# A change to a kernel

A Trainium2 kernel in raw Bass. Each change is traced through the code before it is run; then its result is given, and at the end why.

## The inputs

The reference program's inputs, by name, type and shape:

~~~text
x: float32 [128, 128, 256]
ctx_1024: float32 [128, 128, 256]
mask_1x1xSxS2_ik0: int32 [1, 1, 128, 128]
g_xattn: float32 [1]
g_ffn: float32 [1]
L0_xattn_Wv: float32 [256, 256]
L0_xattn_bv: float32 [256]
L0_xattn_Wk: float32 [256, 256]
L0_xattn_bk: float32 [256]
L0_xattn_Wq: float32 [256, 256]
L0_xattn_bq: float32 [256]
L0_xattn_Wo: float32 [256, 256]
L0_xattn_bo: float32 [256]
L0_ffn_weight: float32 [256, 256]
L0_ffn_aux_weight1: float32 [256, 256]
L0_ffn_aux_weight2: float32 [256, 256]
L0_ffn_bias: float32 [256]
~~~

## The kernel

This version passes the check below. Parts that the changes do not touch are left out, as marked.

~~~python
from contextlib import ExitStack
import concourse.bass as bass
from concourse import mybir
F32 = mybir.dt.float32
F32R = mybir.dt.float32r
BF16 = mybir.dt.bfloat16
I32 = mybir.dt.int32
ACT = mybir.ActivationFunctionType
ALU = mybir.AluOpType
AX = mybir.AxisListType
P = 128
E = 256
KT = E // P
H = 16
D = E // H
G = 4
ROWS = 2 * D
SLOTS = H // G
PAIR = 2
TOK = PAIR * P
X_RING = 8
Y_RING = 4
V_RING = 3
EPS = 1e-5
FAR = 2.0 ** 100
def gated_xattn_block(nc, x, ctx, mask, g_xattn, g_ffn, Wv, bv, Wk, bk, Wq, bq, Wo, bo,
                      W1, W2, W3, b_ffn, out):
    NP = x.shape[0] // PAIR
    NB = NP * PAIR
    LAST = NP + 5
    x_v = x.rearrange("(p b) s e -> s p b e", b=PAIR)
    ctx_v = ctx.rearrange("(p b) s e -> s p b e", b=PAIR)
    out_v = out.rearrange("(p b) s e -> s p b e", b=PAIR)
    with ExitStack() as stack:
        def sb(name, shape, dt=F32):
            return stack.enter_context(nc.sbuf_tensor(name, shape, dt))
        def psum(name, shape):
            return stack.enter_context(nc.psum_tensor(name, shape, F32))
        def sem(name):
            return stack.enter_context(nc.semaphore(name))
# ... lines 41 to 47 left out
        wq_s, wk_s, wv_s, wo_s, wf_s = (sb(n, [P, 2, KT, E], F32R) for n in ("wq_s", "wk_s", "wv_s", "wo_s", "wf_s"))
# ... lines 49 to 53 left out
        bo_raw, bo_wide, bf_wide = sb("bo_raw", [1, E]), sb("bo_wide", [P, E]), sb("bf_wide", [P, E])
        ones_row = sb("ones_row", [1, P])
        c_eps, c_minus_half = sb("c_eps", [P, 2 * PAIR]), sb("c_minus_half", [P, 2 * PAIR])
        gates, tgates = sb("gates", [P, 2]), sb("tgates", [P, 2])
        x_in = [sb(f"x_in{i}", [P, PAIR, E]) for i in range(X_RING)]
        ctx_in = [sb(f"ctx_in{i}", [P, PAIR, E]) for i in range(2)]
        xn, yn = sb("xn", [P, PAIR, E]), sb("yn", [P, PAIR, E])
        xT, cT, yT, aT = (sb(n, [P, 2, KT, TOK], F32R) for n in ("xT", "cT", "yT", "aT"))
# ... lines 62 to 67 left out
        a_rows, den_wide, a_norm = (sb(n, [P, KT * TOK]) for n in ("a_rows", "den_wide", "a_norm"))
        den, den_r = sb("den", [P, 32]), sb("den_r", [P, 32])
        y = [sb(f"y{i}", [P, PAIR, E]) for i in range(Y_RING)]
        th = sb("th", [P, PAIR, E])
        stat6 = sb("stat6", [P, 2, PAIR, 6])
        stat2 = [sb(f"stat2{i}", [P, 2, PAIR, 2]) for i in range(2)]
        ln_t = sb("ln_t", [P, 5, 2 * PAIR])
        wT_s, w23_s, w123_s, wo_g = y[1], y[2], y[3], yn
        scratch_a = nc.dram_tensor("scratch_a", [2, P, KT * TOK], F32, kind="Internal").ap()
        scratch_r = nc.dram_tensor("scratch_r", [2 * G, KT * TOK], F32, kind="Internal").ap()
        ps_s = psum("ps_s", [P, G, SLOTS, P])
        ps_x = psum("ps_x", [P, SLOTS, P])
        ps_m = [psum(f"ps_m{i}", [P, 512]) for i in range(3)]
        BANK = {"xT": 0, "k": 0, "cT": 1, "q": 1, "v": 1, "yT": 0, "o": 2, "f": 2}
        def bank(name, p):
            return ps_m[2 if p == 0 and name in ("xT", "v") else BANK[name]]
        x_landed = [sem(f"x_landed{i}") for i in range(X_RING)]
        ctx_landed = [sem(f"ctx_landed{i}") for i in range(2)]
        y_stored = [sem(f"y_stored{i}") for i in range(Y_RING)]
        wk_landed, wq_landed, wv_landed, qk_bias_landed, mask_landed, gates_landed = (sem(n) for n in (
            "wk_landed", "wq_landed", "wv_landed", "qk_bias_landed", "mask_landed", "gates_landed"))
        ffn_landed, out_landed, bf_landed = sem("ffn_landed"), sem("out_landed"), sem("bf_landed")
        sa_landed, a_landed, den_landed, r_landed, wide_landed = (sem(n) for n in (
            "sa_landed", "a_landed", "den_landed", "r_landed", "wide_landed"))
# ... lines 92 to 102 left out
             "k_ready", "q_done", "q_ready", "v_done", "v_ready", "o_done", "y_ready", "f_done", "f_kept", "f_biased", "th_ready",
             "th_gated", "res_ready", "stat1_ready", "stat2_ready", "recip_ready", "a_norm_ready", "aT_high", "aT_ready",
             "x_biased"))
        xn_ready, yn_ready = sem("xn_ready"), sem("yn_ready")
        (s_done, max_ready, max_turned, q_ready2, t_done, t_masked, probs_ready, pv_done, a_ready) = (sem(n) for n in (
            "s_done", "max_ready", "max_turned", "q_ready2", "t_done", "t_masked", "probs_ready", "pv_done", "a_ready"))
        ln_step, dve_step = sem("ln_step"), sem("dve_step")
        IDENT = 2
        RSTD = 8
        block = stack.enter_context(nc.Block())
        def wait(eng, semaphore, value):
            if value > 0:
                eng.wait_ge(semaphore, value)
        def is_pair(p):
            return 0 <= p < NP
        def is_batch(i):
            return 0 <= i < NB
        def flat(a):
            return a.rearrange("p a b -> p (a b)")
        def heads_of(slot):
            return [(j, (slot // 2) * 2 * G + 2 * j + slot % 2) for j in range(G)]
        @block.sync
        def _(sp):
            def load_weight(dst, src, landed):
                sp.dma_start(dst[:], src.rearrange("(k p) n -> p k n", p=P)).then_inc(landed, 16)
            def load_column(dst, src, landed):
                sp.dma_start(dst[:], src.rearrange("(k p) -> p k", p=P), allow_slow_non_contiguous=True).then_inc(landed, 16)
            def load_x(p):
                wait(sp, y_ready, p - X_RING + 1)
                sp.dma_start(x_in[p % X_RING][:], x_v[:, p]).then_inc(x_landed[p % X_RING], 16)
            def load_ctx(p):
                wait(sp, cT_done, p - 1)
                sp.dma_start(ctx_in[p % 2][:], ctx_v[:, p]).then_inc(ctx_landed[p % 2], 16)
            def load_first():
                load_x(0)
# ... lines 138 to 153 left out
            def load_later():
                for dst, src in ((w2_s, W2), (w3_s, W3), (w1_s, W1)):
                    load_weight(dst, src, ffn_landed)
                for m in range(KT):
                    for a in range(2):
                        sp.dma_start(wo_raw[a * 64:(a + 1) * 64, m, :], wo_rows(Wo, m)[a]).then_inc(out_landed, 16)
                        sp.dma_start(bv_c[a * 64:(a + 1) * 64, m:m + 1],
                                     bv.rearrange("(m j a d) -> m a j d", m=KT, a=2, d=D)[m, a].unsqueeze(2),
                                     allow_slow_non_contiguous=True).then_inc(out_landed, 16)
                sp.dma_start(bo_raw[:], bo.rearrange("(a n) -> a n", a=1)).then_inc(out_landed, 16)
                sp.dma_start(bf_wide[:], b_ffn.rearrange("(a n) -> a n", a=1).to_broadcast([P, E])).then_inc(bf_landed, 16)
                load_ctx(2)
                load_x(3)
            def write_reciprocals(p):
                sp.wait_ge(recip_ready, p + 1)
                wait(sp, wide_landed, 16 * p)
                sp.dma_start(scratch_r, den_r[:]).then_inc(r_landed, 16)
            def read_wide(p):
                sp.wait_ge(r_landed, 16 * (p + 1))
                wait(sp, a_norm_ready, p)
                sp.dma_start(den_wide[:], scratch_r.unsqueeze(1).to_broadcast([2 * G, D, KT * TOK])).then_inc(wide_landed, 16)
            def write_a(p):
                sp.wait_ge(a_ready, 2 * p + 2)
                wait(sp, a_landed, 16 * p)
                wait(sp, den_landed, 16 * p)
                sp.dma_start(scratch_a.rearrange("a r c -> r a c"),
                             a_den[p % 2][:].rearrange("p a m n q -> p a (m n q)")).then_inc(sa_landed, 16)
            def read_den(p):
                sp.wait_ge(sa_landed, 16 * (p + 1))
                wait(sp, recip_ready, p)
                rows = scratch_a.rearrange("a (j r) c -> (a j) r c", j=G)
                sp.dma_start(den[:], rows[:, D, :]).then_inc(den_landed, 16)
            def read_a(p):
                wait(sp, a_norm_ready, p)
                rows = scratch_a.rearrange("a (j r) c -> (a j) r c", j=G)
                sp.dma_start(a_rows[:], rows[:, 0:D, :]).then_inc(a_landed, 16)
            def store(p):
                sp.wait_ge(res_ready, p + 1)
                sp.dma_start(out_v[:, p], y[p % Y_RING][:]).then_inc(y_stored[p % Y_RING], 16)
            load_first()
            load_later()
            for t in range(LAST + 2):
                if is_pair(t - 7):
                    store(t - 7)
                if t > 0 and is_pair(t + 2):
                    load_ctx(t + 2)
                if is_pair(t - 2):
                    write_a(t - 2)
                    read_den(t - 2)
                    read_a(t - 2)
                if is_pair(t + 4):
                    load_x(t + 4)
                if is_pair(t - 2):
                    write_reciprocals(t - 2)
                    read_wide(t - 2)
            for i in range(Y_RING):
                sp.wait_ge(y_stored[i], 16 * (NP // Y_RING))
        @block.gpsimd
        def _(pool):
            for tile, value in ((c_eps, EPS), (c_minus_half, -0.5)):
                nc.gpsimd.memset(tile[:], value)
            nc.gpsimd.memset(ident[:], 0.0).then_inc(consts_ready, 1)
            pool.wait_ge(consts_ready, 1)
            nc.gpsimd.affine_select(out=ident[:], in_=ident[:], compare_op=ALU.not_equal, fill=1.0, base=0,
                                    pattern=[[-1, P]], channel_multiplier=1).then_inc(consts_ready, 1)
            def rstd(run):
                vp, r, a, b, nm = (ln_t[:, j, :] for j in range(5))
                moments = stat2[run % 2][:].rearrange("p a b z -> p (a b) z")
                mean, var = moments[:, :, 0], moments[:, :, 1]
                nc.gpsimd.tensor_tensor(vp, var, c_eps[:], ALU.add).then_inc(ln_step, 1)
                pool.wait_ge(ln_step, RSTD * run + 1)
                nc.gpsimd.tensor_tensor(r, vp, c_minus_half[:], ALU.pow).then_inc(ln_step, 1)
                pool.wait_ge(ln_step, RSTD * run + 2)
                nc.gpsimd.tensor_tensor(a, r, r, ALU.mult).then_inc(ln_step, 1)
                pool.wait_ge(ln_step, RSTD * run + 3)
                nc.gpsimd.tensor_tensor(b, a, vp, ALU.mult).then_inc(ln_step, 1)
                pool.wait_ge(ln_step, RSTD * run + 4)
                nc.gpsimd.tensor_scalar(a, b, -0.5, 1.5, ALU.mult, ALU.add).then_inc(ln_step, 1)
                pool.wait_ge(ln_step, RSTD * run + 5)
                nc.gpsimd.tensor_tensor(r, r, a, ALU.mult).then_inc(ln_step, 1)
                pool.wait_ge(ln_step, RSTD * run + 6)
                nc.gpsimd.tensor_tensor(a, mean, r, ALU.mult).then_inc(ln_step, 1)
                pool.wait_ge(ln_step, RSTD * run + 7)
                nc.gpsimd.tensor_scalar(nm, a, -1.0, None, ALU.mult).then_inc(ln_step, 1)
                pool.wait_ge(ln_step, RSTD * run + 8)
# ... lines 239 to 243 left out
            def normalise_x(p):
                wait(pool, xT_done, p)
                pool.wait_ge(x_landed[p % X_RING], 16 * (p // X_RING + 1))
                normalise(0, xn, x_in[p % X_RING], xn_ready)
            def normalise_y(p):
                wait(pool, yT_done, p)
                pool.wait_ge(y_ready, p + 1)
                normalise(1, yn, y[p % Y_RING], yn_ready)
            def add_out_bias(p):
                if p == 0:
                    pool.wait_ge(bo_ready, 1)
                pool.wait_ge(xn_ready, PAIR * (p + 1))
                tile = x_in[p % X_RING][:]
                nc.gpsimd.tensor_tensor(tile, tile, bo_wide[:].unsqueeze(1).to_broadcast([P, PAIR, E]), ALU.add).then_inc(x_biased, 1)
            def divide_a(p):
                pool.wait_ge(a_landed, 16 * (p + 1))
                pool.wait_ge(wide_landed, 16 * (p + 1))
                wait(pool, aT_ready, p)
                nc.gpsimd.tensor_tensor(a_norm[:], a_rows[:], den_wide[:], ALU.mult).then_inc(a_norm_ready, 1)
            def low_of_a(p):
                pool.wait_ge(aT_high, p + 1)
                wait(pool, o_done, p)
                nc.gpsimd.tensor_tensor(flat(aT[:, 1]), a_norm[:], flat(aT[:, 0]), ALU.subtract).then_inc(aT_ready, 1)
            def add_ffn_bias(p):
                if p == 0:
                    pool.wait_ge(bf_landed, 16)
                pool.wait_ge(f_kept, p + 1)
                nc.gpsimd.tensor_tensor(th[:], th[:], bf_wide[:].unsqueeze(1).to_broadcast([P, PAIR, E]), ALU.add).then_inc(f_biased, 1)
            def finish(p):
                pool.wait_ge(th_ready, p + 1)
                nc.gpsimd.tensor_scalar(flat(th[:]), flat(th[:]), tgates[:, 1:2], None, ALU.mult).then_inc(th_gated, 1)
                pool.wait_ge(th_gated, p + 1)
                tile = flat(y[p % Y_RING][:])
                nc.gpsimd.tensor_tensor(tile, tile, flat(th[:]), ALU.add).then_inc(res_ready, 1)
            for i in range(2):
                nc.gpsimd.memset(neg_max[i][:], 0.0).then_inc(zeros_ready, 1)
            pool.wait_ge(stat1_ready, 1)
            rstd(0)
            normalise_x(0)
            nc.gpsimd.memset(ones_row[:], 1.0).then_inc(ones_ready, 1)
            nc.gpsimd.memset(v_ones[0][:].rearrange("p a b c -> p (a b c)"), 1.0).then_inc(ones_ready, 1)
            pool.wait_ge(stat1_ready, 2)
            rstd(1)
            normalise_x(1)
            for i in range(1, V_RING):
                nc.gpsimd.memset(v_ones[i][:].rearrange("p a b c -> p (a b c)"), 1.0).then_inc(ones_ready, 1)
            for t in range(LAST + 1):
                if is_pair(t - 6):
                    add_ffn_bias(t - 6)
                    finish(t - 6)
                if is_pair(t - 3):
                    divide_a(t - 3)
                if is_pair(t - 2):
                    add_out_bias(t - 2)
                if is_pair(t + 2) or is_pair(t - 4):
                    if is_pair(t + 2):
                        pool.wait_ge(stat1_ready, t + 3)
                    if is_pair(t - 4):
                        pool.wait_ge(stat2_ready, t - 3)
                    rstd(t + 2)
                if is_pair(t + 2):
                    normalise_x(t + 2)
                if is_pair(t - 4):
                    normalise_y(t - 4)
                if is_pair(t - 3):
                    low_of_a(t - 3)
        @block.tensor
        def _(pe):
            PARTS = ((0, 0), (0, 1), (1, 0))
            TERMS = [(k, a, b) for k in range(KT) for a, b in PARTS]
            def transposes(dst, src):
                for k in range(KT):
                    for b in range(PAIR):
                        last = nc.tensor.transpose(dst[:, k * TOK + b * P:k * TOK + (b + 1) * P], src[:, b, k * P:(k + 1) * P], ident[:])
                return last
            def project_T(dst, w, src):
# ... lines 320 to 323 left out
                return last
            def project(dst, src, w):
                for i in range(PAIR):
                    for n, (k, a, b) in enumerate(TERMS):
                        last = nc.tensor.matmul(dst[:, i * E:(i + 1) * E], src[:, a, k, i * P:(i + 1) * P], w[:, b, k, :],
                                                start=(n == 0), stop=(n == len(TERMS) - 1))
                return last
            def turn_ctx(p):
                if p == 1:
                    pe.wait_ge(q_ready, 1)
                if p > 1:
                    pe.wait_ge(v_ready, p)
                pe.wait_ge(ctx_landed[p % 2], 16 * (p // 2 + 1))
                transposes(bank("cT", p), ctx_in[p % 2]).then_inc(cT_done, 1)
            def turn_x(p):
                wait(pe, k_ready, p)
                pe.wait_ge(xn_ready, PAIR * (p + 1))
                transposes(bank("xT", p), xn).then_inc(xT_done, 1)
            def turn_y(p):
                if p + 6 < NP:
                    pe.wait_ge(xT_ready, p + 7)
                else:
                    pe.wait_ge(k_ready, NP)
                pe.wait_ge(yn_ready, PAIR * (p + 1))
                transposes(bank("yT", p), yn).then_inc(yT_done, 1)
            def make_k(p):
                if p == 0:
                    pe.wait_ge(wk_ready, 1)
                if p > 0:
                    pe.wait_ge(xT_ready, p + 1)
                wait(pe, yT_ready, p - 5)
                pe.wait_ge(cT_ready, p + 1)
                project_T(bank("k", p), wk_s, cT).then_inc(k_done, 1)
            def make_q(p):
                if p == 0:
                    pe.wait_ge(wq_ready, 1)
                pe.wait_ge(cT_ready, p + 1)
                pe.wait_ge(xT_ready, p + 1)
                project_T(bank("q", p), wq_s, xT).then_inc(q_done, 1)
            def make_v(p):
                if p == 0:
                    pe.wait_ge(wv_ready, 1)
                    pe.wait_ge(xT_ready, 1)
                if p > 0:
                    pe.wait_ge(q_ready, p + 1)
                project(bank("v", p), cT, wv_s).then_inc(v_done, 1)
            def make_o(p):
                if p == 0:
                    pe.wait_ge(wo_ready, 1)
                wait(pe, f_kept, p - 1)
                pe.wait_ge(aT_ready, p + 1)
                project(bank("o", p), aT, wo_s).then_inc(o_done, 1)
            def make_f(p):
                if p == 0:
                    pe.wait_ge(wf_ready, 1)
                pe.wait_ge(y_ready, min(p + 2, NP))
                pe.wait_ge(yT_ready, p + 1)
                project(bank("f", p), yT, wf_s).then_inc(f_done, 1)
            def scores(i):
                p, n = i // 2, i % 2
                pe.wait_ge(k_ready, p + 1)
                pe.wait_ge(q_ready, p + 1)
                wait(pe, t_masked, i - 1)
                for s in range(SLOTS):
                    for j in range(G):
                        rows = slice(j * ROWS, (j + 1) * ROWS)
                        nc.tensor.matmul(ps_s[:, j, s, :], q_aug[p % 2][rows, n, s, :], k_aug[p % 2][rows, n, s, :],
                                         start=(s == 0), stop=False, tile_position=(j * ROWS, 0), skip_group_check=True)
                for r in range(G):
                    rows = slice(r * ROWS, (r + 1) * ROWS)
                    for c in range(G):
                        last = nc.tensor.matmul(ps_s[c * ROWS:(c + 1) * ROWS, r], ident_4[rows, :],
                                                far_4[rows, c, :].unsqueeze(1).to_broadcast([ROWS, SLOTS, P]), start=False, stop=True,
                                                tile_position=(r * ROWS, c * ROWS), skip_group_check=True)
                last.then_inc(s_done, 1)
            def turn_max(i):
                pe.wait_ge(max_ready, i + 1)
                wait(pe, a_ready, i - 2)
                for a in range(2):
                    last = nc.tensor.transpose(ps_x[:, a, :], neg_max[i % 2][:, a * D:a * D + P], ident[:])
                last.then_inc(max_turned, 1)
            def scores_T(i):
                p, n = i // 2, i % 2
                pe.wait_ge(q_ready2, i + 1)
                pe.wait_ge(max_ready, min(i + 2, NB))
                for s in range(SLOTS):
                    for j in range(G):
                        rows = slice(j * ROWS, (j + 1) * ROWS)
                        last = nc.tensor.matmul(ps_s[:, j, s, :], k_aug[p % 2][rows, n, s, :], q_aug[p % 2][rows, n, s, :],
                                                start=True, stop=True, tile_position=(j * ROWS, 0))
                last.then_inc(t_done, 1)
            def weigh_values(i):
                p, n = i // 2, i % 2
                pe.wait_ge(v_ready, p + 1)
                pe.wait_ge(probs_ready, i + 1)
                pe.wait_ge(q_ready2, min(i + 3, NB))
                wait(pe, a_ready, i)
                for s in range(SLOTS):
                    for j, h in heads_of(s):
                        last = nc.tensor.matmul(ps_x[j * ROWS:(j + 1) * ROWS, s, :], v_ones[p % V_RING][:, n, h, :],
                                                probs[i % 2][:, j, s, :], start=True, stop=True, tile_position=(0, j * ROWS))
                last.then_inc(pv_done, 1)
            def turn_weight(w):
                for k in range(KT):
                    for j in range(KT):
                        last = nc.tensor.transpose(ps_m[2][:, j * E + k * P:j * E + (k + 1) * P], w[:, k, j * P:(j + 1) * P], ident[:])
                last.then_inc(product_done, 1)
            def multiply(w_T, rhs):
                for m in range(KT):
# ... lines 433 to 436 left out
            def product(stage):
# ... lines 438 to 450 left out
                if stage == 4:
# ... lines 452 to 457 left out
                    for k in range(KT):
                        last = nc.tensor.matmul(o, bv_wide[:, k, :], wo_raw[:, k, :], start=False, stop=(k == KT - 1))
                    last.then_inc(bias_done, 1)
            pe.wait_ge(consts_ready, IDENT)
            turn_ctx(0)
            make_k(0)
            turn_x(0)
            make_q(0)
            pe.wait_ge(far_ready, 1)
            nc.tensor.transpose(ps_x[:, 0, :], far[:], ident[:]).then_inc(far_turned, 1)
            make_v(0)
            pe.wait_ge(farT_ready, 1)
            for t in range(LAST + 1):
                for half in range(2):
                    i = 2 * t + half
                    if is_batch(i - 1):
                        turn_max(i - 1)
                    if is_batch(i):
                        scores(i)
                    if is_batch(i - 3):
                        weigh_values(i - 3)
                    if half == 0:
                        if is_pair(t - 4):
                            make_o(t - 4)
                        if is_pair(t - 5):
                            turn_y(t - 5)
                        if t == 0:
                            turn_ctx(1)
# ... lines 486 to 497 left out
                            turn_ctx(t + 2)
                        if is_pair(t - 5):
                            make_f(t - 5)
                        if is_pair(t + 2):
                            turn_x(t + 2)
                    product(i)
        @block.scalar
        def _(act):
            def high(dst, src, done, count, ready):
                act.wait_ge(done, count)
                nc.scalar.activation(flat(dst[:, 0]), src, ACT.Copy).then_inc(ready, 1)
            def high_of_ctx(p):
                wait(act, k_done, p)
                wait(act, v_done, p)
                high(cT, bank("cT", p)[:], cT_done, p + 1, cT_high)
            def high_of_x(p):
                wait(act, q_done, p)
                high(xT, bank("xT", p)[:], xT_done, p + 1, xT_high)
            def high_of_y(p):
                wait(act, f_done, p)
                high(yT, bank("yT", p)[:], yT_done, p + 1, yT_high)
            def high_of_a(p):
                wait(act, o_done, p)
                high(aT, a_norm[:], a_norm_ready, p + 1, aT_high)
            def spread(dst, src, scale, bias, ready):
                for m in range(KT):
                    for a in range(2):
                        last = nc.scalar.activation(dst[:, :, 2 * m + a, :], src[:, m * TOK:(m + 1) * TOK].rearrange("p (n q) -> p n q", q=P),
                                                    ACT.Identity, bias=bias[:, m, a:a + 1], scale=scale[:, a:a + 1])
                last.then_inc(ready, 1)
            def spread_k(p):
                act.wait_ge(k_done, p + 1)
                wait(act, t_done, 2 * (p - 1))
                spread(k_aug[p % 2], bank("k", p), parity, k_bias, k_ready)
            def spread_q(p):
                act.wait_ge(q_done, p + 1)
                wait(act, t_done, 2 * (p - 1))
                spread(q_aug[p % 2], bank("q", p), q_scale, q_bias, q_ready)
            def keep_v(p):
                if p < V_RING:
                    act.wait_ge(ones_ready, p + 2)
                act.wait_ge(v_done, p + 1)
                wait(act, pv_done, 2 * (p - V_RING + 1))
                nc.scalar.activation(v_ones[p % V_RING][:].rearrange("p n h c -> p (n h) c")[:, :, 0:D],
                                     bank("v", p)[:].rearrange("p (g d) -> p g d", d=D), ACT.Copy).then_inc(v_ready, 1)
            def exponents(i):
                act.wait_ge(t_masked, i + 1)
                tile = probs[i % 2][:].rearrange("p j s q -> p (j s q)")
                nc.scalar.activation(tile, tile, ACT.Exp).then_inc(probs_ready, 1)
            def keep_a(i):
                p, n = i // 2, i % 2
                act.wait_ge(pv_done, i + 1)
                wait(act, sa_landed, 16 * (p - 1))
                nc.scalar.activation(a_den[p % 2][:, :, :, n, :].rearrange("p a m q -> p m a q"),
                                     ps_x[:].rearrange("p (m a) q -> p m a q", a=2), ACT.Copy).then_inc(a_ready, 1)
            def keep_f(p):
                act.wait_ge(f_done, p + 1)
                wait(act, res_ready, p)
                nc.scalar.activation(flat(th[:]), bank("f", p)[:], ACT.Copy).then_inc(f_kept, 1)
            def tanh(p):
                act.wait_ge(f_biased, p + 1)
                nc.scalar.activation(flat(th[:]), flat(th[:]), ACT.Tanh).then_inc(th_ready, 1)
            def split(dst, src, landed):
                act.wait_ge(landed, 16)
                nc.scalar.activation(flat(dst[:, 0]), flat(src[:]), ACT.Copy).then_inc(w_high, 1)
            high_of_ctx(0)
            split(wk_s, wk_raw, wk_landed)
            split(wq_s, wq_raw, wq_landed)
            split(wv_s, wv_raw, wv_landed)
            high_of_x(0)
            act.wait_ge(biases_ready, 1)
            spread_k(0)
            spread_q(0)
            keep_v(0)
            act.wait_ge(gates_landed, 16 * 2)
            nc.scalar.activation(tgates[:], gates[:], ACT.Tanh).then_inc(gates_ready, 1)
            for t in range(LAST + 1):
                if is_batch(2 * t - 2):
                    exponents(2 * t - 2)
                if is_batch(2 * t - 3):
                    keep_a(2 * t - 3)
                if is_pair(t - 6):
                    tanh(t - 6)
# ... lines 581 to 588 left out
                    exponents(2 * t - 1)
                if is_pair(t + 1):
                    spread_k(t + 1)
                    keep_v(t + 1)
                if is_batch(2 * t - 2):
                    keep_a(2 * t - 2)
                if is_pair(t - 3):
                    high_of_a(t - 3)
                if is_pair(t + 2):
                    high_of_ctx(t + 2)
                if is_pair(t - 5):
                    keep_f(t - 5)
                if is_pair(t + 2):
                    high_of_x(t + 2)
                if t == 2:
                    act.wait_ge(out_weight, 1)
                    for dst, src in ((wo_s, wo_g), (wf_s, w123_s)):
                        nc.scalar.activation(flat(dst[:, 0]), flat(src[:]), ACT.Copy).then_inc(out_high, 1)
        @block.vector
        def _(dve):
            def setup_spreads():
                dve.wait_ge(consts_ready, IDENT)
                nc.vector.tensor_reduce(parity[:], ident[:].rearrange("p (j a d) -> p a j d", j=G, a=2), AX.XY, ALU.add)
                columns = ident[:].rearrange("p (j c) -> p c j", j=G)
                nc.vector.tensor_reduce(ident_sum[:], columns, AX.X, ALU.add)
                for m in range(KT):
                    for a in range(2):
                        last = nc.vector.tensor_reduce(one_row[:, m, a:a + 1], columns[:, 2 * m + a + D * (1 - a), :], AX.X, ALU.add)
                last.then_inc(spreads_ready, 1)
            def setup_biases():
                dve.wait_ge(spreads_ready, 1)
                nc.vector.tensor_copy(ident_4[:], ident_sum[:])
                dve.wait_ge(qk_bias_landed, 16 * 2)
                nc.vector.tensor_scalar(q_scale[:], parity[:], float(D) ** -0.5, None, ALU.mult).then_inc(scales_ready, 1)
                wide = [P, KT, 2]
                nc.vector.tensor_tensor(k_bias[:], bk_c[:].unsqueeze(2).to_broadcast(wide), parity[:].unsqueeze(1).to_broadcast(wide),
# ... lines 625 to 629 left out
            def rest(dst, src, high, count, ready):
                dve.wait_ge(high, count)
                nc.vector.tensor_tensor(flat(dst[:, 1]), flat(src[:]), flat(dst[:, 0]), ALU.subtract).then_inc(ready, 1)
            def setup_mask():
                dve.wait_ge(mask_landed, 16 * (1 + G))
                nc.vector.tensor_scalar(far_4[:].rearrange("p c k -> p (c k)"), mask_4[:].rearrange("p c k -> p (c k)"), 0, -FAR,
                                        ALU.is_equal, ALU.mult)
                nc.vector.tensor_scalar(far[:], mask_i[:], 0, -FAR, ALU.is_equal, ALU.mult).then_inc(far_ready, 1)
            def keep_far():
                dve.wait_ge(far_turned, 1)
                nc.vector.tensor_copy(far_T[:], ps_x[:, 0, :]).then_inc(farT_ready, 1)
            def keep_product(stage):
# ... lines 642 to 645 left out
                if stage == 0:
                    dve.wait_ge(out_landed, 16 * (4 * KT + 1))
                    nc.vector.tensor_copy(bv_wide[:], bv_c[:].unsqueeze(2).to_broadcast([P, KT, P])).then_inc(bv_ready, 1)
                if stage == 3:
                    dve.wait_ge(gates_ready, 1)
                    nc.vector.tensor_scalar(flat(wo_g[:]), flat(wo_raw[:]), tgates[:, 0:1], None, ALU.mult).then_inc(out_weight, 1)
                if stage == 4:
                    dve.wait_ge(bias_done, 1)
                    nc.vector.tensor_scalar(bo_wide[:], ps_m[2][:, 0:E], tgates[:, 0:1], None, ALU.mult).then_inc(bo_ready, 1)
            def low(dst, src, high_ready, count, ready):
                dve.wait_ge(high_ready, count)
                nc.vector.tensor_tensor(flat(dst[:, 1]), src, flat(dst[:, 0]), ALU.subtract).then_inc(ready, 1)
            def low_of_ctx(p):
                low(cT, bank("cT", p)[:], cT_high, p + 1, cT_ready)
            def low_of_x(p):
                low(xT, bank("xT", p)[:], xT_high, p + 1, xT_ready)
            def low_of_y(p):
                low(yT, bank("yT", p)[:], yT_high, p + 1, yT_ready)
            steps = [0]
            def moments(which, src, dst, ready):
                for i in range(PAIR):
                    last = nc.vector.bn_stats(stat6[:, which, i, :], src[:, i, :])
                last.then_inc(dve_step, 1)
                steps[0] += 1
                dve.wait_ge(dve_step, steps[0])
                for i in range(PAIR):
                    last = nc.vector.bn_aggr(dst[:, which, i, :], stat6[:, which, i, :])
                last.then_inc(ready, 1)
            def moments_of_x(p):
                dve.wait_ge(x_landed[p % X_RING], 16 * (p // X_RING + 1))
                wait(dve, ln_step, RSTD * (p - 1))
                moments(0, x_in[p % X_RING], stat2[p % 2], stat1_ready)
            def maxima(i):
# ... lines 679 to 682 left out
            def append_max(i):
                dve.wait_ge(max_turned, i + 1)
                q = q_aug[i // 2 % 2][:, i % 2].rearrange("p (m a) q -> p m (a q)", a=2)
                rows = ps_x[:, 0:2, :].rearrange("p a q -> p (a q)").unsqueeze(1).to_broadcast([P, KT, 2 * P])
                nc.vector.tensor_tensor(q, q, rows, ALU.add).then_inc(q_ready2, 1)
            def mask_transposed(i):
                dve.wait_ge(t_done, i + 1)
                wait(dve, pv_done, i - 1)
                nc.vector.tensor_tensor(probs[i % 2][:].rearrange("p j s q -> p (j s) q"),
                                        ps_s[:].rearrange("p j s q -> p (j s) q"),
                                        far_T[:].unsqueeze(1).to_broadcast([P, G * SLOTS, P]), ALU.add).then_inc(t_masked, 1)
            def add_residual(p):
                dve.wait_ge(o_done, p + 1)
                dve.wait_ge(x_biased, p + 1)
                wait(dve, y_stored[p % Y_RING], 16 * (p // Y_RING))
                nc.vector.tensor_tensor(flat(y[p % Y_RING][:]), bank("o", p)[:], flat(x_in[p % X_RING][:]), ALU.add).then_inc(y_ready, 1)
            def moments_of_y(p):
                dve.wait_ge(y_ready, p + 1)
                dve.wait_ge(ln_step, RSTD * (p + 5))
                moments(1, y[p % Y_RING], stat2[p % 2], stat2_ready)
            def reciprocals(p):
                dve.wait_ge(den_landed, 16 * (p + 1))
                wait(dve, r_landed, 16 * p)
                nc.vector.reciprocal(den_r[:], den[:]).then_inc(recip_ready, 1)
            for i in range(2):
                nc.vector.memset(stat2[i][:].rearrange("p a b c -> p (a b c)"), 1.0)
            setup_spreads()
            moments_of_x(0)
            setup_biases()
            low_of_ctx(0)
            rest(wk_s, wk_raw, w_high, 1, wk_ready)
            rest(wq_s, wq_raw, w_high, 2, wq_ready)
            rest(wv_s, wv_raw, w_high, 3, wv_ready)
            moments_of_x(1)
            low_of_x(0)
            setup_mask()
            keep_far()
            dve.wait_ge(zeros_ready, 2)
            for t in range(LAST + 1):
                if is_batch(2 * t - 1):
                    append_max(2 * t - 1)
                if t == 0:
                    moments_of_x(2)
                if t > 0 and is_pair(t + 1):
                    low_of_ctx(t + 1)
# ... lines 728 to 750 left out
                if is_batch(2 * t):
                    mask_transposed(2 * t)
                keep_product(2 * t + 1)
                if t == 2:
                    rest(wo_s, wo_g, out_high, 1, wo_ready)
                    rest(wf_s, w123_s, out_high, 2, wf_ready)
_INS = ["x", "ctx_1024", "mask_1x1xSxS2_ik0", "g_xattn", "g_ffn", "L0_xattn_Wv", "L0_xattn_bv", "L0_xattn_Wk",
        "L0_xattn_bk", "L0_xattn_Wq", "L0_xattn_bq", "L0_xattn_Wo", "L0_xattn_bo", "L0_ffn_weight",
        "L0_ffn_aux_weight1", "L0_ffn_aux_weight2", "L0_ffn_bias"]
def kernel(**inputs):
    import numpy as np
    import concourse.bacc as bacc
    from concourse.bass_utils import run_bass_kernel_spmd
    nc = bacc.Bacc("TRN2", target_bir_lowering=False, num_devices=1)
    arrays, args = {}, []
    for name in _INS:
        a = np.ascontiguousarray(inputs[name])
        arrays[f"in_{name}"] = a
        args.append(nc.dram_tensor(f"in_{name}", a.shape, mybir.dt.from_np(a.dtype), kind="ExternalInput").ap())
    shape = np.shape(inputs["x"])
    args.append(nc.dram_tensor("out_0", shape, F32, kind="ExternalOutput").ap())
# ... lines 772 to 775 left out
~~~

## The check

Each version is built for the chip and then run in the instruction-level simulator with its race detector on. The run must end, and the outputs must be finite and agree with the reference within bounds. A version can fail by a data race, a semaphore race, a deadlock, NaN or inf, wrong values, a read of memory that it has not written, or a refusal by the build. The simulator fills memory that was never written with NaN and refuses most reads of bytes that still belong to an earlier tile. The race detector takes semaphore waits and drains, with what follows from them, as order. Queue order serves between TensorE's matmuls and transposes, except in the row-tile case below; on another engine it does not order a compute instruction's write after an earlier compute instruction's read, whatever the distance. It also counts as data races, when nothing orders them, two engines on one PSUM bank and 32-partition quadrant, reads included; two matmuls from different row tiles of one tiling mode into one bank and quadrant; and two Pool instructions in which different Q7 cores both read or both write the same 16 partitions, the cores being counted from each operand's start partition. A wait on an engine's compute instruction covers its earlier compute instructions. Most reads of SBUF or PSUM bytes last written under another tensor's name are refused, padding included.

## Change 1, to the kernel above

~~~diff
--- before.py
+++ after.py
@@ -27,7 +27,7 @@
                       W1, W2, W3, b_ffn, out):
     NP = x.shape[0] // PAIR
     NB = NP * PAIR
-    LAST = NP + 5
+    END = NP - 6
     x_v = x.rearrange("(p b) s e -> s p b e", b=PAIR)
     ctx_v = ctx.rearrange("(p b) s e -> s p b e", b=PAIR)
     out_v = out.rearrange("(p b) s e -> s p b e", b=PAIR)
@@ -72,6 +72,7 @@
         stat6 = sb("stat6", [P, 2, PAIR, 6])
         stat2 = [sb(f"stat2{i}", [P, 2, PAIR, 2]) for i in range(2)]
         ln_t = sb("ln_t", [P, 5, 2 * PAIR])
+        ln_v = sb("ln_v", [P, 5, PAIR])
         wT_s, w23_s, w123_s, wo_g = y[1], y[2], y[3], yn
         scratch_a = nc.dram_tensor("scratch_a", [2, P, KT * TOK], F32, kind="Internal").ap()
         scratch_r = nc.dram_tensor("scratch_r", [2 * G, KT * TOK], F32, kind="Internal").ap()
@@ -80,7 +81,11 @@
         ps_m = [psum(f"ps_m{i}", [P, 512]) for i in range(3)]
         BANK = {"xT": 0, "k": 0, "cT": 1, "q": 1, "v": 1, "yT": 0, "o": 2, "f": 2}
         def bank(name, p):
-            return ps_m[2 if p == 0 and name in ("xT", "v") else BANK[name]]
+            if p == 0 and name in ("xT", "v"):
+                return ps_m[2]
+            if p >= NP - 3 and name == "o" or p == NP - 1 and name == "yT":
+                return ps_m[1]
+            return ps_m[0 if p == NP - 1 and name == "f" else BANK[name]]
         x_landed = [sem(f"x_landed{i}") for i in range(X_RING)]
         ctx_landed = [sem(f"ctx_landed{i}") for i in range(2)]
         y_stored = [sem(f"y_stored{i}") for i in range(Y_RING)]
@@ -106,7 +111,7 @@
         xn_ready, yn_ready = sem("xn_ready"), sem("yn_ready")
         (s_done, max_ready, max_turned, q_ready2, t_done, t_masked, probs_ready, pv_done, a_ready) = (sem(n) for n in (
             "s_done", "max_ready", "max_turned", "q_ready2", "t_done", "t_masked", "probs_ready", "pv_done", "a_ready"))
-        ln_step, dve_step = sem("ln_step"), sem("dve_step")
+        ln_step, ln_v_step, dve_step = sem("ln_step"), sem("ln_v_step"), sem("dve_step")
         IDENT = 2
         RSTD = 8
         block = stack.enter_context(nc.Block())
@@ -117,6 +122,12 @@
             return 0 <= p < NP
         def is_batch(i):
             return 0 <= i < NB
+        def yn_of(p):
+            return ctx_in[0] if p == NP - 1 else yn
+        def yT_of(p):
+            return xT if p == NP - 1 else yT
+        def th_of(p):
+            return xn if p == NP - 1 else th
         def flat(a):
             return a.rearrange("p a b -> p (a b)")
         def heads_of(slot):
@@ -192,7 +203,7 @@
                 sp.dma_start(out_v[:, p], y[p % Y_RING][:]).then_inc(y_stored[p % Y_RING], 16)
             load_first()
             load_later()
-            for t in range(LAST + 2):
+            for t in range(NP):
                 if is_pair(t - 7):
                     store(t - 7)
                 if t > 0 and is_pair(t + 2):
@@ -206,6 +217,24 @@
                 if is_pair(t - 2):
                     write_reciprocals(t - 2)
                     read_wide(t - 2)
+            y3, y2, y1, last = NP - 4, NP - 3, NP - 2, NP - 1
+            store(NP - 7)
+            write_a(y1)
+            read_den(y1)
+            read_a(y1)
+            write_reciprocals(y1)
+            store(NP - 6)
+            read_wide(y1)
+            write_a(last)
+            read_den(last)
+            write_reciprocals(last)
+            read_a(last)
+            read_wide(last)
+            store(NP - 5)
+            store(y3)
+            store(y2)
+            store(y1)
+            store(last)
             for i in range(Y_RING):
                 sp.wait_ge(y_stored[i], 16 * (NP // Y_RING))
         @block.gpsimd
@@ -287,7 +316,7 @@
             normalise_x(1)
             for i in range(1, V_RING):
                 nc.gpsimd.memset(v_ones[i][:].rearrange("p a b c -> p (a b c)"), 1.0).then_inc(ones_ready, 1)
-            for t in range(LAST + 1):
+            for t in range(NP):
                 if is_pair(t - 6):
                     add_ffn_bias(t - 6)
                     finish(t - 6)
@@ -295,18 +324,26 @@
                     divide_a(t - 3)
                 if is_pair(t - 2):
                     add_out_bias(t - 2)
-                if is_pair(t + 2) or is_pair(t - 4):
-                    if is_pair(t + 2):
-                        pool.wait_ge(stat1_ready, t + 3)
-                    if is_pair(t - 4):
-                        pool.wait_ge(stat2_ready, t - 3)
-                    rstd(t + 2)
+                if t == NP - 1:
+                    add_out_bias(t - 1)
+                    add_out_bias(t)
+                if is_pair(t + 2):
+                    pool.wait_ge(stat1_ready, t + 3)
+                if is_pair(t - 4):
+                    pool.wait_ge(stat2_ready, t - 3)
+                rstd(t + 2)
                 if is_pair(t + 2):
                     normalise_x(t + 2)
                 if is_pair(t - 4):
                     normalise_y(t - 4)
                 if is_pair(t - 3):
                     low_of_a(t - 3)
+            for p in range(NP - 4, NP - 1):
+                pool.wait_ge(stat2_ready, p + 1)
+                rstd(p + 6)
+                normalise_y(p)
+            pool.wait_ge(ln_v_step, 1)
+            nc.gpsimd.tensor_tensor(ln_v[:, 1, :], ln_v[:, 0, :], c_minus_half[:, 0:PAIR], ALU.pow).then_inc(ln_v_step, 1)
         @block.tensor
         def _(pe):
             PARTS = ((0, 0), (0, 1), (1, 0))
@@ -344,8 +381,9 @@
                     pe.wait_ge(xT_ready, p + 7)
                 else:
                     pe.wait_ge(k_ready, NP)
+                wait(pe, yT_ready, p if p < NP - 1 else 0)
                 pe.wait_ge(yn_ready, PAIR * (p + 1))
-                transposes(bank("yT", p), yn).then_inc(yT_done, 1)
+                transposes(bank("yT", p), yn_of(p)).then_inc(yT_done, 1)
             def make_k(p):
                 if p == 0:
                     pe.wait_ge(wk_ready, 1)
@@ -370,15 +408,22 @@
             def make_o(p):
                 if p == 0:
                     pe.wait_ge(wo_ready, 1)
-                wait(pe, f_kept, p - 1)
+                if p < NP - 3:
+                    wait(pe, f_kept, p - 1)
+                else:
+                    pe.wait_ge(v_ready, NP)
+                    pe.wait_ge(y_ready, p)
                 pe.wait_ge(aT_ready, p + 1)
                 project(bank("o", p), aT, wo_s).then_inc(o_done, 1)
             def make_f(p):
                 if p == 0:
                     pe.wait_ge(wf_ready, 1)
-                pe.wait_ge(y_ready, min(p + 2, NP))
+                if p < NP - 4:
+                    pe.wait_ge(y_ready, p + 2)
+                elif p < NP - 1:
+                    pe.wait_ge(f_biased, p)
                 pe.wait_ge(yT_ready, p + 1)
-                project(bank("f", p), yT, wf_s).then_inc(f_done, 1)
+                project(bank("f", p), yT_of(p), wf_s).then_inc(f_done, 1)
             def scores(i):
                 p, n = i // 2, i % 2
                 pe.wait_ge(k_ready, p + 1)
@@ -398,7 +443,7 @@
                 last.then_inc(s_done, 1)
             def turn_max(i):
                 pe.wait_ge(max_ready, i + 1)
-                wait(pe, a_ready, i - 2)
+                wait(pe, a_ready, i - 2 if i < NB - 1 else i - 1)
                 for a in range(2):
                     last = nc.tensor.transpose(ps_x[:, a, :], neg_max[i % 2][:, a * D:a * D + P], ident[:])
                 last.then_inc(max_turned, 1)
@@ -416,7 +461,7 @@
                 p, n = i // 2, i % 2
                 pe.wait_ge(v_ready, p + 1)
                 pe.wait_ge(probs_ready, i + 1)
-                pe.wait_ge(q_ready2, min(i + 3, NB))
+                pe.wait_ge(q_ready2, i + 3 if i < NB - 3 else min(i + 2, NB))
                 wait(pe, a_ready, i)
                 for s in range(SLOTS):
                     for j, h in heads_of(s):
@@ -467,7 +512,7 @@
             nc.tensor.transpose(ps_x[:, 0, :], far[:], ident[:]).then_inc(far_turned, 1)
             make_v(0)
             pe.wait_ge(farT_ready, 1)
-            for t in range(LAST + 1):
+            for t in range(NP):
                 for half in range(2):
                     i = 2 * t + half
                     if is_batch(i - 1):
@@ -476,6 +521,8 @@
                         scores(i)
                     if is_batch(i - 3):
                         weigh_values(i - 3)
+                    if i == NB - 1:
+                        weigh_values(i - 2)
                     if half == 0:
                         if is_pair(t - 4):
                             make_o(t - 4)
@@ -501,6 +548,25 @@
                         if is_pair(t + 2):
                             turn_x(t + 2)
                     product(i)
+            y4, y3, y2, y1, last = (NP - n for n in range(5, 0, -1))
+            turn_max(NB - 1)
+            scores_T(NB - 1)
+            weigh_values(NB - 2)
+            make_o(y3)
+            turn_y(y4)
+            weigh_values(NB - 1)
+            make_o(y2)
+            make_f(y4)
+            turn_y(y3)
+            make_o(y1)
+            make_f(y3)
+            turn_y(y2)
+            make_f(y2)
+            make_o(last)
+            turn_y(y1)
+            make_f(y1)
+            turn_y(last)
+            make_f(last)
         @block.scalar
         def _(act):
             def high(dst, src, done, count, ready):
@@ -514,8 +580,8 @@
                 wait(act, q_done, p)
                 high(xT, bank("xT", p)[:], xT_done, p + 1, xT_high)
             def high_of_y(p):
-                wait(act, f_done, p)
-                high(yT, bank("yT", p)[:], yT_done, p + 1, yT_high)
+                wait(act, f_done, p if p < NP - 1 else 0)
+                high(yT_of(p), bank("yT", p)[:], yT_done, p + 1, yT_high)
             def high_of_a(p):
                 wait(act, o_done, p)
                 high(aT, a_norm[:], a_norm_ready, p + 1, aT_high)
@@ -556,7 +622,7 @@
                 nc.scalar.activation(flat(th[:]), bank("f", p)[:], ACT.Copy).then_inc(f_kept, 1)
             def tanh(p):
                 act.wait_ge(f_biased, p + 1)
-                nc.scalar.activation(flat(th[:]), flat(th[:]), ACT.Tanh).then_inc(th_ready, 1)
+                nc.scalar.activation(flat(th_of(p)[:]), flat(th_of(p)[:]), ACT.Tanh).then_inc(th_ready, 1)
             def split(dst, src, landed):
                 act.wait_ge(landed, 16)
                 nc.scalar.activation(flat(dst[:, 0]), flat(src[:]), ACT.Copy).then_inc(w_high, 1)
@@ -571,7 +637,7 @@
             keep_v(0)
             act.wait_ge(gates_landed, 16 * 2)
             nc.scalar.activation(tgates[:], gates[:], ACT.Tanh).then_inc(gates_ready, 1)
-            for t in range(LAST + 1):
+            for t in range(NP):
                 if is_batch(2 * t - 2):
                     exponents(2 * t - 2)
                 if is_batch(2 * t - 3):
@@ -592,11 +658,13 @@
                     keep_v(t + 1)
                 if is_batch(2 * t - 2):
                     keep_a(2 * t - 2)
+                if t == NP - 1:
+                    keep_a(2 * t - 1)
                 if is_pair(t - 3):
                     high_of_a(t - 3)
                 if is_pair(t + 2):
                     high_of_ctx(t + 2)
-                if is_pair(t - 5):
+                if is_pair(t - 5) and t - 5 < END:
                     keep_f(t - 5)
                 if is_pair(t + 2):
                     high_of_x(t + 2)
@@ -604,6 +672,25 @@
                     act.wait_ge(out_weight, 1)
                     for dst, src in ((wo_s, wo_g), (wf_s, w123_s)):
                         nc.scalar.activation(flat(dst[:, 0]), flat(src[:]), ACT.Copy).then_inc(out_high, 1)
+            y4, y3, y2, y1, last = (NP - n for n in range(5, 0, -1))
+            exponents(NB - 2)
+            tanh(END)
+            keep_a(NB - 2)
+            exponents(NB - 1)
+            high_of_a(y2)
+            high_of_y(y4)
+            keep_a(NB - 1)
+            high_of_a(y1)
+            high_of_y(y3)
+            tanh(y4)
+            tanh(y3)
+            high_of_y(y2)
+            high_of_a(last)
+            tanh(y2)
+            high_of_y(y1)
+            tanh(y1)
+            high_of_y(last)
+            tanh(last)
         @block.vector
         def _(dve):
             def setup_spreads():
@@ -660,7 +747,7 @@
             def low_of_x(p):
                 low(xT, bank("xT", p)[:], xT_high, p + 1, xT_ready)
             def low_of_y(p):
-                low(yT, bank("yT", p)[:], yT_high, p + 1, yT_ready)
+                low(yT_of(p), bank("yT", p)[:], yT_high, p + 1, yT_ready)
             steps = [0]
             def moments(which, src, dst, ready):
                 for i in range(PAIR):
@@ -704,6 +791,46 @@
                 dve.wait_ge(den_landed, 16 * (p + 1))
                 wait(dve, r_landed, 16 * p)
                 nc.vector.reciprocal(den_r[:], den[:]).then_inc(recip_ready, 1)
+            def divide_last_a(p):
+                dve.wait_ge(a_landed, 16 * (p + 1))
+                dve.wait_ge(wide_landed, 16 * (p + 1))
+                dve.wait_ge(aT_ready, p)
+                nc.vector.tensor_tensor(a_norm[:], a_rows[:], den_wide[:], ALU.mult).then_inc(a_norm_ready, 1)
+            def low_of_last_a(p):
+                low(aT, a_norm[:], aT_high, p + 1, aT_ready)
+            def bias_f(p):
+                if p == END:
+                    dve.wait_ge(res_ready, p)
+                dve.wait_ge(f_done, p + 1)
+                if END < p < NP - 1:
+                    dve.wait_ge(res_ready, p)
+                nc.vector.tensor_tensor(flat(th_of(p)[:]).rearrange("p (a b) -> p a b", a=PAIR), bank("f", p)[:].rearrange("p (a b) -> p a b", a=PAIR),
+                                        bf_wide[:].unsqueeze(1).to_broadcast([P, PAIR, E]), ALU.add).then_inc(f_biased, 1)
+            def finish_last(p):
+                dve.wait_ge(th_ready, p + 1)
+                tile = flat(y[p % Y_RING][:])
+                nc.vector.scalar_tensor_tensor(tile, flat(th_of(p)[:]), tgates[:, 1:2], tile, ALU.mult, ALU.add).then_inc(res_ready, 1)
+            def normalise_last_y(p):
+                dve.wait_ge(stat2_ready, p + 1)
+                vp, r, a, b, nm = (ln_v[:, j, :] for j in range(5))
+                mean, var = stat2[p % 2][:, 1, :, 0], stat2[p % 2][:, 1, :, 1]
+                nc.vector.tensor_tensor(vp, var, c_eps[:, 0:PAIR], ALU.add).then_inc(ln_v_step, 1)
+                dve.wait_ge(ln_v_step, 2)
+                nc.vector.tensor_tensor(a, r, r, ALU.mult).then_inc(ln_v_step, 1)
+                dve.wait_ge(ln_v_step, 3)
+                nc.vector.tensor_tensor(b, a, vp, ALU.mult).then_inc(ln_v_step, 1)
+                dve.wait_ge(ln_v_step, 4)
+                nc.vector.tensor_scalar(a, b, -0.5, 1.5, ALU.mult, ALU.add).then_inc(ln_v_step, 1)
+                dve.wait_ge(ln_v_step, 5)
+                nc.vector.tensor_tensor(r, r, a, ALU.mult).then_inc(ln_v_step, 1)
+                dve.wait_ge(ln_v_step, 6)
+                nc.vector.tensor_tensor(a, mean, r, ALU.mult).then_inc(ln_v_step, 1)
+                dve.wait_ge(ln_v_step, 7)
+                nc.vector.tensor_scalar(nm, a, -1.0, None, ALU.mult).then_inc(ln_v_step, 1)
+                dve.wait_ge(ln_v_step, 8)
+                for i in range(PAIR):
+                    nc.vector.tensor_scalar(yn_of(p)[:, i, :], y[p % Y_RING][:, i, :], r[:, i:i + 1], nm[:, i:i + 1],
+                                            ALU.mult, ALU.add).then_inc(yn_ready, 1)
             for i in range(2):
                 nc.vector.memset(stat2[i][:].rearrange("p a b c -> p (a b c)"), 1.0)
             setup_spreads()
@@ -718,7 +845,7 @@
             setup_mask()
             keep_far()
             dve.wait_ge(zeros_ready, 2)
-            for t in range(LAST + 1):
+            for t in range(NP):
                 if is_batch(2 * t - 1):
                     append_max(2 * t - 1)
                 if t == 0:
@@ -754,6 +881,43 @@
                 if t == 2:
                     rest(wo_s, wo_g, out_high, 1, wo_ready)
                     rest(wf_s, w123_s, out_high, 2, wf_ready)
+            y4, y3, y2, y1, last = (NP - n for n in range(5, 0, -1))
+            append_max(NB - 1)
+            bias_f(END)
+            mask_transposed(NB - 1)
+            divide_last_a(y2)
+            reciprocals(y1)
+            add_residual(y3)
+            moments_of_y(y3)
+            low_of_last_a(y2)
+            finish_last(END)
+            low_of_y(y4)
+            divide_last_a(y1)
+            add_residual(y2)
+            moments_of_y(y2)
+            low_of_last_a(y1)
+            bias_f(y4)
+            reciprocals(last)
+            low_of_y(y3)
+            finish_last(y4)
+            add_residual(y1)
+            moments_of_y(y1)
+            bias_f(y3)
+            low_of_y(y2)
+            divide_last_a(last)
+            finish_last(y3)
+            bias_f(y2)
+            low_of_last_a(last)
+            add_residual(last)
+            moments_of_y(last)
+            normalise_last_y(last)
+            low_of_y(y1)
+            finish_last(y2)
+            bias_f(y1)
+            low_of_y(last)
+            finish_last(y1)
+            bias_f(last)
+            finish_last(last)
 _INS = ["x", "ctx_1024", "mask_1x1xSxS2_ik0", "g_xattn", "g_ffn", "L0_xattn_Wv", "L0_xattn_bv", "L0_xattn_Wk",
         "L0_xattn_bk", "L0_xattn_Wq", "L0_xattn_bq", "L0_xattn_Wo", "L0_xattn_bo", "L0_ffn_weight",
         "L0_ffn_aux_weight1", "L0_ffn_aux_weight2", "L0_ffn_bias"]
~~~

### Trace

1. Diff, in order.
- `LAST` becomes `END = NP - 6`.
- New SBUF tile `ln_v` (`[P, 5, 2]` fp32, 40 bytes a partition).
- `bank()` moves late "o" and last "yT" to `ps_m[1]`, and last "f" to `ps_m[0]`.
- New semaphore `ln_v_step`; aliases `yn_of`, `yT_of`, `th_of` (`ctx_in[0]`, `xT`, `xn` for the last pair).
- SP loop stops at NP, then a straight tail of stores and round trips.
- Pool loop stops at NP; `add_out_bias` for the last two pairs moves up; tail of `rstd`/`normalise_y` and one `pow`.
- PE: `turn_y`, `make_o`, `make_f`, `turn_max` and `weigh_values` waits change; one early `weigh_values`; tail.
- ACT: `high_of_y` and `tanh` use the aliases; extra `keep_a`; `keep_f` limited by `t - 5 < END`; tail.
- DVE: five new functions and a tail.

2. Pair numbers. `store(NP - 7)` and the final `y_stored` waits (`NP // Y_RING`) suit NP = 8, used below: NB = 16, END = 2, y4 = 3, y3 = 4, y2 = 5, y1 = 6, last = 7. Formulas in NP are kept beside the numbers.

3. `rstd` counts. Runs 0 and 1 precede the loop, `rstd(t + 2)` gives runs 2..9, and the Pool tail gives 10, 11, 12 for pairs 4, 5, 6. Does `moments_of_y(7)` wait for too much? It asks for `RSTD * 12`, which is runs 0..11, and run 11 is pair 5's. Run p + 6 has the parity of p, so `stat2[p % 2]` matches. For pair 4 the request is `RSTD * 9`, reached in the loop. These counts agree.

4. `ln_v_step`. DVE's `vp` brings 1; Pool waits for 1 and its `pow` brings 2; DVE waits for 2 and then steps 3..8 with a wait before each dependent instruction. Could another increment satisfy a wait? Only one is outstanding at a time. Plane 0 is written before Pool reads it, plane 1 by Pool before DVE reads it. Pool's `pow` follows `normalise_y(6)`, so DVE's two `yn_ready` increments follow Pool's 14, and `turn_y(7)`'s 16 is unambiguous. `yn_of(7)` is `ctx_in[0]`, last read by `turn_ctx(6)`, whose `cT_done` precedes the `cT_high` that DVE waited on in `low_of_ctx(6)`. No fault there.

5. Early attention work at i = 15. `weigh_values(12)`, then `weigh_values(13)`, whose waits are `v_ready` 7, `probs_ready` 14, `q_ready2` min(15, 16) = 15, and `a_ready` 13. ACT at t = 7 runs `keep_a(11)`, `exponents(13)`, `keep_a(12)` and the added `keep_a(13)`; `a_ready` 13 comes from `keep_a(12)`. `turn_max(14)` comes earlier in the same PE half, and its transposes in `ps_x` are read by `append_max(14)`, the 15th `q_ready2`. So the `ps_x` overwrite is ordered. The tail's `turn_max(15)` asks for `a_ready` 14, met by `keep_a(13)`.

6. DVE up to its first wait on pair 4's output. `append_max(15)`, then `bias_f(2)` waits for `res_ready` 2 (Pool `finish(1)`, at t = 7) and `f_done` 3 (`make_f(2)`, at t = 7). It writes `th`, whose last reader is `finish(1)`. `divide_last_a(5)` waits for `aT_ready` 5, from Pool's `low_of_a(4)` at t = 7, which is also after ACT read `a_norm`. Those orders hold. Next come `reciprocals(6)` and `add_residual(4)`, which needs `o_done` 5.

7. `make_o(4)`. The PE tail runs `turn_max(15)`, `scores_T(15)`, `weigh_values(14)`, then `make_o(y3)` with y3 = NP - 4. The changed body is `if p < NP - 3: wait(pe, f_kept, p - 1)`. With p = 4, 4 < 5 is true, so PE waits for `f_kept` >= 3, generally NP - 5. How many `f_kept` increments exist? The only printed one is in `keep_f`: `nc.scalar.activation(flat(th[:]), bank("f", p)[:], ACT.Copy).then_inc(f_kept, 1)`.

8. Counting `keep_f` calls. The guard is `if is_pair(t - 5) and t - 5 < END:` for t in 0..7. t = 5 calls `keep_f(0)`; t = 6 calls `keep_f(1)`; t = 7 has t - 5 = 2, and 2 < 2 is false. That gives 2 increments, generally NP - 6. The ACT tail contains `exponents`, `tanh`, `keep_a`, `high_of_a` and `high_of_y`, with no `keep_f`. Pair END's bank is read by `bias_f(END)` on DVE, which increments `f_biased`, not `f_kept`.

9. Could a hidden line supply the third increment? The lines left out of ACT's loop are unseen; however, in the version before, each pair's `keep_f` is called by the printed line and `add_ffn_bias` waits on `f_kept` p + 1, which a second increment for a pair would contradict. The diff touches no other `f_kept`. The count stays at NP - 6 while the wait wants NP - 5, for any NP.

10. Is the wait skipped for small NP? `wait` skips only values not above 0, and `store(NP - 7)` implies NP of at least 7. For NP = 8 the value is 3. Earlier trips are fine: the last `make_o` in the loop is `make_o(3)`, asking for `f_kept` 2, exactly the final count. The other branch (`v_ready` NP and `y_ready` p) begins at pair NP - 3 = 5, one pair after the one that lost its `f_kept`.

11. Consequence. PE's instruction stream stops at that wait, so `o_done` stays at 4. DVE stops at `add_residual(4)` (`o_done` 5), Pool at `stat2_ready` 5, and ACT soon after: `high_of_a(5)` asks for `o_done` 5. SP may advance some round trips, then its stores wait for `res_ready` values that never come. Nothing in these queues can raise `f_kept`. The Trainium skill's hang page names an unsatisfiable set of semaphore waits as a usual cause of a kernel-level hang.

12. Remaining places. `make_f` asks for `f_biased` p for pairs 4..6: Pool gives 2 and DVE the rest, so those counts agree. `scalar_tensor_tensor` in `finish_last` has two SBUF inputs starting at partition 0, so the quadrants match. `ln_v` adds only 40 bytes a partition.

13. Weighing. Nothing before PE's stop was found racing in the printed lines, and the missing `f_kept` increment stops PE on every schedule. The forecast is a hang at `make_o(NP - 4)`, waiting for one more `f_kept` than `keep_f` supplies.

Verdict before the run: it deadlocks (chance of passing: 3 in 100).

### Result

The version deadlocked.

~~~text
DeadlockException: Deadlock detected!
simulate(): machine quiescent with 13 timeline(s) still parked — deadlock:
  Core 0: PE is stuck at I-19459 (EventSemaphore, just before kernel.py:365): f_kept (Sem169) is 58 and must be >= 59. Everything found on this core that adds to it has run; ACT I-22306 (Activation, kernel.py:622) is the last in program order.
  Core 0: SP is stuck at I-1376 (DMACopy, kernel.py:203): res_ready (Sem173) is 58 and must be >= 59. DVE I-25127 (TensorScalarPtr, kernel.py:812) would add 1, but comes 8 instructions after I-25115, where DVE is stuck; 5 more instructions would add to it.
  Core 0: PL is stuck at I-4002 (TensorTensor, kernel.py:252): stat2_ready (Sem175) is 60 and must be >= 61. DVE 
~~~

## Trying a fix

Steps 7 and 8 found this fault. PE's line reports `f_kept` at 58 where 59 is needed: NP is 64, so this is `make_o(60)`. PE's repair, if pair 60's "o" stays in `ps_m[2]`, must order `make_o(60)` after that bank's reader, here `bias_f(58)`; that reader raises `f_biased` to 59.

~~~diff
--- before.py
+++ after.py
@@ -409,6 +409,8 @@
                 if p == 0:
                     pe.wait_ge(wo_ready, 1)
-                if p < NP - 3:
+                if p < NP - 4:
                     wait(pe, f_kept, p - 1)
+                elif p == NP - 4:
+                    pe.wait_ge(f_biased, p - 1)
                 else:
                     pe.wait_ge(v_ready, NP)
~~~

Pool raises `f_biased` to 58 and `bias_f(58)` to 59. That call needs `max_turned` 128, `res_ready` 58 and `f_done` 59, all supplied before `make_o(60)`, so no cycle forms. `make_f(58)` already waited for `y_ready` 60, which covers the earlier o. The later tail counts also close when followed by hand. The remaining risk is a race in the tail or in unseen lines that the deadlock hid; a pass is likely. Chance of passing: 85 in 100.

The patched version passed the check.

The run confirms that the tail ends, without a race, once `make_o(60)` waits for `bias_f(58)`; the patched version was not run on a chip. The patch cures the fault: it awaits the bank's actual reader, needed before pair 60's "o" overwrites `ps_m[2]`. It gives up no part of the change. Calling `keep_f(END)` again would also supply the count, but would take `bias_f(END)`'s read of the bank back to ACT.

## Why change 1 failed

The rule that decides the case comes from the code's counts: a wait for more than all its increments supply never ends. Before the change, `keep_f` ran for each pair over the longer loop, so `wait(pe, f_kept, p - 1)` was always supplied and also covered the last read of "f" in the bank. The Trainium skill's hang page lists unsatisfiable waits as a usual cause, so a chip would hang too (not run).

The trace in hindsight. Steps 7 and 8 decided it, and both hold: the wait wants NP - 5 and the guard gives NP - 6. Step 11's chain also agrees: its `stat2_ready` 5 at NP = 8 is NP - 3, printed as 61.

Step 9 rested on ACT lines left out. The message settles that doubt, because everything found that adds to `f_kept` had run. NP = 8 in step 2 was an illustration; the formulas carried over to 64. The trace named no second fault, and the patched version's pass showed none behind the first.

To carry over. When a change moves the last trips of a producer to another engine with another semaphore, recount the old semaphore's total and compare it with the largest value that any remaining wait asks of it, including a wait for a later pair that reuses the same bank.
